# Column-chunked W2 loading and hi/lo splitting, with the prologues of ACT and DVE re-interleaved and per-chunk waits for the second layer

A Trainium2 kernel in raw Bass, reviewed for correctness before it was run.

## The reference

~~~python
import numpy as np
import jax
import jax.numpy as jnp
def _softmax(x, axis=-1):
    return jax.nn.softmax(x, axis=axis)
def _gelu(x):
    return jax.nn.gelu(x, approximate=True)
def _silu(x):
    return jax.nn.silu(x)
def _sigmoid(x):
    return jax.nn.sigmoid(x)
def _layernorm(x, axis=-1, eps=1e-05):
    m = jnp.mean(x, axis=axis, keepdims=True)
    v = jnp.var(x, axis=axis, keepdims=True)
    return (x - m) / jnp.sqrt(v + eps)
def _scatter_add(tgt, idx, src, axis=0):
    return tgt.at[idx].add(src)
def _segment_sum(src, seg, n):
    return jax.ops.segment_sum(src, seg, n)
kernel_name = 'mk_rec_standalone_d1_rec_r8_a02c5e'
def setup_inputs(seed: int=0):
    np.random.seed(seed)
    _w = jnp.asarray
    def _rec_inputs():
        import jax
        import jax.numpy as jnp
        _rk = jax.random.key(seed)
        r_d_onehot = jax.random.bernoulli(jax.random.fold_in(_rk, 1), 0.1429, (1024, 7)).astype(jnp.float32)
        r_cat_b_ix = jax.random.randint(jax.random.fold_in(_rk, 2), (1024,), 9, 9999, jnp.int32)
        r_hvb_ix = jnp.stack([jax.random.randint(jax.random.fold_in(jax.random.fold_in(_rk, 3), 0), (1024,), 34, 49994, jnp.int32), jax.random.randint(jax.random.fold_in(jax.random.fold_in(_rk, 3), 1), (1024,), 31, 49999, jnp.int32), jax.random.randint(jax.random.fold_in(jax.random.fold_in(_rk, 3), 2), (1024,), 7, 6250, jnp.int32), jax.random.randint(jax.random.fold_in(jax.random.fold_in(_rk, 3), 3), (1024,), 5, 49901, jnp.int32), jax.random.randint(jax.random.fold_in(jax.random.fold_in(_rk, 3), 4), (1024,), 13, 49967, jnp.int32), jax.random.randint(jax.random.fold_in(jax.random.fold_in(_rk, 3), 5), (1024,), 7, 6249, jnp.int32), jax.random.randint(jax.random.fold_in(jax.random.fold_in(_rk, 3), 6), (1024,), 3, 49969, jnp.int32), jax.random.randint(jax.random.fold_in(jax.random.fold_in(_rk, 3), 7), (1024,), 11, 49979, jnp.int32)], axis=1)
        r_hvf_ix = jnp.stack([jax.random.randint(jax.random.fold_in(jax.random.fold_in(_rk, 4), 0), (1024,), 9, 49998, jnp.int32), jax.random.randint(jax.random.fold_in(jax.random.fold_in(_rk, 4), 1), (1024,), 41, 49957, jnp.int32), jax.random.randint(jax.random.fold_in(jax.random.fold_in(_rk, 4), 2), (1024,), 10, 49996, jnp.int32), jax.random.randint(jax.random.fold_in(jax.random.fold_in(_rk, 4), 3), (1024,), 18, 49972, jnp.int32), jax.random.randint(jax.random.fold_in(jax.random.fold_in(_rk, 4), 4), (1024,), 4, 49975, jnp.int32), jax.random.randint(jax.random.fold_in(jax.random.fold_in(_rk, 4), 5), (1024,), 1, 49949, jnp.int32), jax.random.randint(jax.random.fold_in(jax.random.fold_in(_rk, 4), 6), (1024,), 2, 49935, jnp.int32), jax.random.randint(jax.random.fold_in(jax.random.fold_in(_rk, 4), 7), (1024,), 32, 6249, jnp.int32)], axis=1)
        r_hvb_top = 0.00241105 + 0.999324 * jax.random.normal(jax.random.fold_in(_rk, 5), (1024, 256), jnp.float32)
        r_hvf_top = -0.00245836 + 0.999122 * jax.random.normal(jax.random.fold_in(_rk, 6), (1024, 256), jnp.float32)
        return (r_d_onehot, r_cat_b_ix, r_hvb_ix, r_hvf_ix, r_hvb_top, r_hvf_top)
    r_d_onehot, r_cat_b_ix, r_hvb_ix, r_hvf_ix, r_hvb_top, r_hvf_top = _rec_inputs()
    def _L0_rec_setup():
        import jax, jax.numpy as jnp
        import numpy as np
        B, NNZ = (256, 8)
        CAT_V, HVEC_V = (1250, 6250)
        SYN, SEM = (128, 256)
        HIDDEN, OUT = (1024, 1250)
        def _multi_hot(ix, vocab):
            rows = jnp.arange(ix.shape[0])[:, None]
            return jnp.zeros((ix.shape[0], vocab), dtype=jnp.float32).at[rows, ix].set(1.0)
        key = jax.random.key(seed)
        ks = jax.random.split(key, 12)
        d_onehot = jax.nn.one_hot(jax.random.randint(ks[0], (B,), 0, 7), 7, dtype=jnp.float32)
        cat_b_ix = jax.random.randint(ks[1], (B,), 0, CAT_V)
        hvb_ix = jax.random.randint(ks[2], (B, NNZ), 0, HVEC_V)
        hvf_ix = jax.random.randint(ks[3], (B, NNZ), 0, HVEC_V)
        hvb_top = jax.random.normal(ks[4], (B, SEM), dtype=jnp.float32)
        hvf_top = jax.random.normal(ks[5], (B, SEM), dtype=jnp.float32)
        cat_embeds = jax.random.normal(ks[6], (CAT_V, SYN), dtype=jnp.float32) * 0.02
        hvec_embeds = jax.random.normal(ks[7], (HVEC_V, SEM), dtype=jnp.float32) * 0.02
        in_dim = 7 + SYN + 2 * SEM
        W1 = jax.random.normal(ks[8], (HIDDEN, in_dim), dtype=jnp.float32) / np.sqrt(in_dim)
        b1 = jnp.zeros((HIDDEN,), dtype=jnp.float32)
        W2 = jax.random.normal(ks[9], (OUT, HIDDEN), dtype=jnp.float32) / np.sqrt(HIDDEN)
        b2 = jnp.zeros((OUT,), dtype=jnp.float32)
        return {'d_onehot': d_onehot, 'cat_b_ix': cat_b_ix, 'hvb_ix': hvb_ix, 'hvf_ix': hvf_ix, 'hvb_top': hvb_top, 'hvf_top': hvf_top, 'cat_embeds': cat_embeds, 'hvec_embeds': hvec_embeds, 'W1': W1, 'b1': b1, 'W2': W2, 'b2': b2}
    _L0_rec_all = _L0_rec_setup()
    _L0_rec_in = {k: v for k, v in _L0_rec_all.items() if k in ('cat_embeds', 'hvec_embeds', 'W1', 'b1', 'W2', 'b2')}
    del _L0_rec_all
    return {'r_d_onehot': r_d_onehot, 'r_cat_b_ix': r_cat_b_ix, 'r_hvb_ix': r_hvb_ix, 'r_hvf_ix': r_hvf_ix, 'r_hvb_top': r_hvb_top, 'r_hvf_top': r_hvf_top, 'L0_rec_cat_embeds': _L0_rec_in['cat_embeds'], 'L0_rec_hvec_embeds': _L0_rec_in['hvec_embeds'], 'L0_rec_W1': _L0_rec_in['W1'], 'L0_rec_b1': _L0_rec_in['b1'], 'L0_rec_W2': _L0_rec_in['W2'], 'L0_rec_b2': _L0_rec_in['b2']}
def reference(r_d_onehot, r_cat_b_ix, r_hvb_ix, r_hvf_ix, r_hvb_top, r_hvf_top, L0_rec_cat_embeds, L0_rec_hvec_embeds, L0_rec_W1, L0_rec_b1, L0_rec_W2, L0_rec_b2):
    import jax
    import jax.numpy as jnp
    def _L0_rec_ref(d_onehot, cat_b_ix, hvb_ix, hvf_ix, hvb_top, hvf_top, cat_embeds, hvec_embeds, W1, b1, W2, b2):
        import jax, jax.numpy as jnp
        import numpy as np
        B, NNZ = (256, 8)
        CAT_V, HVEC_V = (1250, 6250)
        SYN, SEM = (128, 256)
        HIDDEN, OUT = (1024, 1250)
        def _multi_hot(ix, vocab):
            rows = jnp.arange(ix.shape[0])[:, None]
            return jnp.zeros((ix.shape[0], vocab), dtype=jnp.float32).at[rows, ix].set(1.0)
        cat_b_embed = cat_embeds[cat_b_ix]
        hvb_mat = _multi_hot(hvb_ix, hvec_embeds.shape[0])
        hvf_mat = _multi_hot(hvf_ix, hvec_embeds.shape[0])
        hvb_embed = hvb_mat @ hvec_embeds + hvb_top
        hvf_embed = hvf_mat @ hvec_embeds + hvf_top
        x = jnp.concatenate([cat_b_embed, hvb_embed, hvf_embed, d_onehot], axis=1)
        x = jax.nn.relu(x @ W1.T + b1)
        x = x @ W2.T + b2
        return jax.nn.log_softmax(x, axis=1)
    y = _L0_rec_ref(r_d_onehot, r_cat_b_ix, r_hvb_ix, r_hvf_ix, r_hvb_top, r_hvf_top, L0_rec_cat_embeds, L0_rec_hvec_embeds, L0_rec_W1, L0_rec_b1, L0_rec_W2, L0_rec_b2)
    return y
_drawn_inputs = setup_inputs
def setup_inputs(seed=0):
    import zlib
    import numpy as np
    out = dict(_drawn_inputs(seed))
    spreads = {'L0_rec_b1': (0.0, 0.8), 'L0_rec_b2': (0.0, 0.581)}
    factors = {'r_d_onehot': 8.0, 'L0_rec_cat_embeds': 64.0, 'L0_rec_hvec_embeds': 23.5}
    for name, (base, spread) in spreads.items():
        noise = np.random.default_rng([zlib.crc32(name.encode()), seed]).standard_normal(out[name].shape)
        drawn = base * np.exp(spread * noise) if base else spread * noise
        out[name] = jnp.asarray(drawn.astype(out[name].dtype))
    for name, factor in factors.items():
        out[name] = (out[name] * factor).astype(out[name].dtype)
    return out
~~~

## The kernel before

This version passed the check below.

~~~python
import concourse.bass as bass
from concourse import mybir
from contextlib import ExitStack
F32, F32R, I32, BF16 = mybir.dt.float32, mybir.dt.float32r, mybir.dt.int32, mybir.dt.bfloat16
ALU = mybir.AluOpType
ACT = mybir.ActivationFunctionType
AX = mybir.AxisListType
P = 128
BATCH, NNZ = 1024, 8
SYN, SEM = 128, 256
CAT_V, HVEC_V = 1250, 6250
HIDDEN, OUT = 1024, 1250
NDIR = 7
TILES = BATCH // P
NIX = 2 * NNZ + 1
XK = (SYN + 2 * SEM) // P
HK = HIDDEN // P
NC1 = 512
NCH = 3
CW = 418
OUTP = NCH * CW
TAIL = NDIR + 1
LO_ROW = 64
TAILK = LO_ROW + TAIL
MARK = 8192.0
PADB = -3.0e38
XA = SYN + SEM
SLOTS = NNZ + 1
def build(nc, ix_d, oneh_d, hvb_top, hvf_top, cat_tab, hvec_tab, w1t, w1tail_d, w2t, b2_d, out):
    with ExitStack() as ctx:
        def sb(name, shape, dt=F32):
            return ctx.enter_context(nc.sbuf_tensor(name, shape, dt))
        def pb(name, shape):
            return ctx.enter_context(nc.psum_tensor(name, shape, F32))
        def sem(name):
            return ctx.enter_context(nc.semaphore(name))
        w1_hi = sb("w1_hi", [P, XK, HIDDEN], F32R)
        w1_lo = sb("w1_lo", [P, XK, HIDDEN], F32R)
        w1_tail = sb("w1_tail", [TAILK, HIDDEN], F32R)
        w2_hi = sb("w2_hi", [P, HK, OUTP], F32R)
        w2_lo = sb("w2_lo", [P, HK, OUTP], F32R)
        b2_all = sb("b2_all", [P, OUTP])
        identity = sb("identity", [P, P])
        rows = sb("rows", [P, 3, OUTP])
        ix_raw = sb("ix_raw", [P, TILES, NIX], I32)
        ix_f = sb("ix_f", [P, TILES, NIX])
        ix_neg = sb("ix_neg", [P, TILES, NIX])
        ix_key = sb("ix_key", [P, TILES, NIX])
        ix_sort = sb("ix_sort", [P, TILES, 2 * NNZ])
        ix_bad = sb("ix_bad", [P, TILES, 2 * NNZ])
        ix_dup = sb("ix_dup", [P, TILES, 2, NNZ])
        ix_all = sb("ix_all", [P, TILES, NIX], I32)
        ix_now = sb("ix_now", [P, 2, NIX], I32)
        w1_tail_raw = sb("w1_tail_raw", [TAILK, HIDDEN])
        got = [sb("got_b", [P, SLOTS * SEM]), sb("got_f", [P, SLOTS * SEM])]
        got_cat = sb("got_cat", [P, SYN])
        x_sum = sb("x_sum", [P, 2, XK * P])
        x_hi = sb("x_hi", [P, XK * P], F32R)
        x_lo = sb("x_lo", [P, XK * P], F32R)
        oneh = sb("oneh", [TAILK, BATCH])
        x_tail = sb("x_tail", [TAILK, 2, P], F32R)
        h_act = sb("h_act", [P, HIDDEN])
        h_hi = sb("h_hi", [P, 2, HIDDEN], F32R)
        h_lo = sb("h_lo", [P, 2, HIDDEN], F32R)
        exps = sb("exps", [P, OUTP], BF16)
        maxes = sb("maxes", [P, 2, NCH])
        neg_max = sb("neg_max", [P, 2])
        exp_sum = sb("exp_sum", [P, 2])
        log_sum = sb("log_sum", [P, 2])
        turned = pb("turned", [P, 2 * NC1])
        hid = pb("hid", [P, HIDDEN])
        logit = pb("logit", [P, NCH, NC1])
        ix_loaded, ix_step = sem("ix_loaded"), sem("ix_step")
        ix_staged = [sem("ix_staged0"), sem("ix_staged1")]
        cat_free = [sem("cat_free0"), sem("cat_free1")]
        oneh_loaded, tails_clear = sem("oneh_loaded"), sem("tails_clear")
        row_loaded = [sem(f"row_loaded{i}") for i in range(3)]
        b2_loaded = sem("b2_loaded")
        pads_set, ident_zero, ident_done = sem("pads_set"), sem("ident_zero"), sem("ident_done")
        w_hi_done, w_lo_done = sem("w_hi_done"), sem("w_lo_done")
        tail_w_loaded, tail_w_done = sem("tail_w_loaded"), sem("tail_w_done")
        zeroed = [[sem(f"zeroed_{g}{u}") for u in range(2)] for g in "bf"]
        top_loaded = [sem("top_b_loaded"), sem("top_f_loaded")]
        gathered = [sem("gathered_b"), sem("gathered_f")]
        cat_gathered, cat_copied = sem("cat_gathered"), sem("cat_copied")
        summed = [sem("summed_b"), sem("summed_f")]
        x_turned, x_hi_done, x_lo_done = ([sem(f"{n}_{part}") for part in "ab"]
                                          for n in ("x_turned", "x_hi_done", "x_lo_done"))
        tail_hi_done, tail_lo_done = sem("tail_hi_done"), sem("tail_lo_done")
        hid_done, act_done = sem("hid_done"), sem("act_done")
        h_turned, h_hi_done, h_lo_done = sem("h_turned"), sem("h_hi_done"), sem("h_lo_done")
        logit_done = [sem(f"logit_done{c}") for c in range(NCH)]
        bank_free = [sem(f"bank_free{c}") for c in range(NCH)]
        row_free = [sem("row_free0"), sem("row_free1")]
        max_done, exp_done, log_done = sem("max_done"), sem("exp_done"), sem("log_done")
        result_done = sem("result_done")
        stored = [sem("stored0"), sem("stored1")]
        parts = [(slice(0, XA), slice(0, XA)), (slice(XA, XK * P), slice(NC1, NC1 + XK * P - XA))]
        pieces = [(w1t[k * P:(k + 1) * P, :], HIDDEN, w1_hi[:, k, :], w1_lo[:, k, :]) for k in range(XK)]
        pieces += [(w2t[k * P:(k + 1) * P, :], OUT, w2_hi[:, k, 0:OUT], w2_lo[:, k, 0:OUT]) for k in range(HK)]
        block = ctx.enter_context(nc.Block())
        @block.sync
        def _(sp):
            def load_piece(n):
                src, width, _, _ = pieces[n]
                sp.dma_start(rows[:, n % 3, 0:width], src).then_inc(row_loaded[n % 3], 16)
            sp.dma_start(ix_raw[:], ix_d).then_inc(ix_loaded, 16)
            for n in range(3):
                load_piece(n)
            sp.wait_ge(tails_clear, 2)
            for at in (0, 32, LO_ROW):
                sp.dma_start(w1_tail_raw[at:at + TAIL, :], w1tail_d).then_inc(tail_w_loaded, 16)
                sp.dma_start(oneh[at:at + TAIL, :], oneh_d).then_inc(oneh_loaded, 16)
            for g, top in enumerate((hvb_top, hvf_top)):
                sp.dma_start(got[g][:, NNZ * SEM:], top[0:P, :]).then_inc(top_loaded[g], 16)
            for n in range(3, len(pieces)):
                sp.wait_ge(w_lo_done, n - 2)
                load_piece(n)
            sp.dma_start(b2_all[:, 0:OUT], b2_d.to_broadcast([P, OUT])).then_inc(b2_loaded, 16)
            def load_tops(t):
                for g, top in enumerate((hvb_top, hvf_top)):
                    sp.wait_ge(summed[g], t)
                    sp.dma_start(got[g][:, NNZ * SEM:], top[bass.ds(t * P, P), :]).then_inc(top_loaded[g], 16)
            def store(t, u):
                sp.wait_ge(result_done, t + 1)
                sp.dma_start(out[bass.ds(t * P, P), :], rows[:, u, 0:OUT]).then_inc(stored[u], 16)
            def free_row(i, u):
                sp.wait_ge(stored[u], 16 * i)
                sp.sem_inc(row_free[u], 1)
            load_tops(1)
            for t in range(2):
                load_tops(t + 2)
                store(t, t)
            with sp.Fori(1, TILES // 2 - 1) as i:
                for u in range(2):
                    free_row(i, u)
                    load_tops(2 * i + u + 2)
                    store(2 * i + u, u)
            for u in range(2):
                free_row(TILES // 2 - 1, u)
                store(TILES - 2 + u, u)
            for u in range(2):
                sp.wait_ge(stored[u], 16 * (TILES // 2))
        @block.gpsimd
        def _(pool):
            for g in range(2):
                pool.memset(got[g][:, 0:NNZ * SEM], 0.0).then_inc(zeroed[g][0], 1)
            pool.memset(identity[:], 0.0).then_inc(ident_zero, 1)
            pool.wait_ge(ident_zero, 1)
            pool.affine_select(out=identity[:], in_=identity[:], compare_op=ALU.not_equal, fill=1.0, base=0,
                               pattern=[[-1, P]], channel_multiplier=1).then_inc(ident_done, 1)
            last_hvec, last_cat = pool.to_reg(HVEC_V - 1), pool.to_reg(CAT_V - 1)
            def gather(n, u):
                pool.wait_ge(ix_loaded, 16)
                pool.wait_ge(ix_staged[u], n)
                pool.wait_ge(cat_free[u], n)
                pool.indirect_dma_start(
                    out=got_cat[:], out_offset=None, in_=cat_tab,
                    in_offset=bass.IndirectOffsetOnAxis(ap=ix_now[:, u, NIX - 1:NIX], axis=0),
                    bounds_check=last_cat, oob_is_err=False).then_inc(cat_gathered, 16)
                for g in range(2):
                    pool.wait_ge(ix_loaded, 16)
                    pool.wait_ge(zeroed[g][u], n)
                    for j in range(NNZ):
                        at = g * NNZ + j
                        pool.indirect_dma_start(
                            out=got[g][:, j * SEM:(j + 1) * SEM], out_offset=None, in_=hvec_tab,
                            in_offset=bass.IndirectOffsetOnAxis(ap=ix_now[:, u, at:at + 1], axis=0),
                            bounds_check=last_hvec, oob_is_err=False).then_inc(gathered[g], 16)
            with pool.Fori(1, TILES // 2 + 1) as n:
                for u in range(2):
                    gather(n, u)
        @block.scalar
        def _(act):
            act.preload_act_table_set("natural_log_exp_and_others")
            def zero(g, t, u):
                act.wait_ge(summed[g], t)
                act.memzero(got[g][:, 0:NNZ * SEM]).then_inc(zeroed[g][u], 1)
            def tail_hi(t, u):
                act.copy(x_tail[:, u, :], oneh[:, bass.ds(t * P, P)]).then_inc(tail_hi_done, 1)
            def x_high(part, t):
                cols, bank = parts[part]
                act.wait_ge(x_turned[part], t + 1)
                act.copy(x_hi[:, cols], turned[:, bank]).then_inc(x_hi_done[part], 1)
            def relu(t):
                act.wait_ge(hid_done, t + 1)
                act.activation(h_act[:], hid[:], ACT.Relu).then_inc(act_done, 1)
            def h_high(t, u):
                for half in range(2):
                    act.wait_ge(h_turned, 2 * t + half + 1)
                    act.copy(h_hi[:, u, half * NC1:(half + 1) * NC1],
                             turned[:, half * NC1:(half + 1) * NC1]).then_inc(h_hi_done, 1)
            def softmax_sum(t, u):
                act.wait_ge(max_done, t + 1)
                act.activation(exps[:], rows[:, u, :], ACT.Exp, bias=neg_max[:, u:u + 1],
                               accum_out=exp_sum[:, u:u + 1]).then_inc(exp_done, 1)
                act.wait_ge(exp_done, t + 1)
                act.activation(log_sum[:, u:u + 1], exp_sum[:, u:u + 1], ACT.Ln).then_inc(log_done, 1)
            def split_high(n):
                act.wait_ge(row_loaded[n % 3], 16 * (n // 3 + 1))
                act.copy(pieces[n][2], rows[:, n % 3, 0:pieces[n][1]]).then_inc(w_hi_done, 1)
            for n in range(3):
                split_high(n)
            act.wait_ge(tail_w_loaded, 48)
            act.copy(w1_tail[:], w1_tail_raw[:]).then_inc(tail_w_done, 1)
            act.wait_ge(oneh_loaded, 48)
            tail_hi(0, 0)
            for n in range(3, XK):
                split_high(n)
            x_high(0, 0)
            zero(0, 1, 1)
            for n in range(XK, XK + 4):
                split_high(n)
            x_high(1, 0)
            zero(1, 1, 1)
            for n in range(XK + 4, XK + HK):
                split_high(n)
            relu(0)
            zero(0, 2, 0)
            h_high(0, 0)
            def step(t, u, more):
                x_high(0, t + 1)
                x_high(1, t + 1)
                tail_hi(t + 1, 1 - u)
                if more:
                    zero(1, t + 2, u)
                relu(t + 1)
                if more:
                    zero(0, t + 3, 1 - u)
                h_high(t + 1, 1 - u)
                softmax_sum(t, u)
            with act.Fori(0, TILES // 2 - 1) as i:
                for u in range(2):
                    step(2 * i + u, u, True)
            step(TILES - 2, 0, False)
            softmax_sum(TILES - 1, 1)
        @block.vector
        def _(dve):
            steps = [0]
            def link(ins):
                steps[0] += 1
                ins.then_inc(ix_step, 1)
                dve.wait_ge(ix_step, steps[0])
            HV = 2 * NNZ
            dve.memset(w1_tail_raw[:], 0.0).then_inc(tails_clear, 1)
            dve.memset(oneh[:], 0.0).then_inc(tails_clear, 1)
            dve.memset(b2_all[:, OUT:], PADB).then_inc(pads_set, 1)
            dve.memset(w2_hi[:, :, OUT:].bitcast(F32), 0.0).then_inc(pads_set, 1)
            dve.memset(w2_lo[:, :, OUT:].bitcast(F32), 0.0).then_inc(pads_set, 1)
            for free in (cat_free[0], *bank_free, *row_free):
                dve.sem_inc(free, 1)
            def prepare(t0, t1):
                raw, f, neg, key = (x[:, t0:t1, :] for x in (ix_raw, ix_f, ix_neg, ix_key))
                link(dve.tensor_copy(f, raw))
                dve.tensor_scalar(neg[:, :, 0:HV], f[:, :, 0:HV], 0.0, float(HVEC_V), ALU.is_lt, ALU.mult)
                link(dve.tensor_scalar(neg[:, :, HV:], f[:, :, HV:], 0.0, float(CAT_V), ALU.is_lt, ALU.mult))
                link(dve.tensor_tensor(f, f, neg, ALU.add))
                dve.tensor_scalar(ix_all[:, t0:t1, HV:], f[:, :, HV:], 0.0, float(CAT_V - 1), ALU.max, ALU.min)
                link(dve.tensor_scalar(neg[:, :, 0:HV], f[:, :, 0:HV], 1.0, None, ALU.add))
                link(dve.scalar_tensor_tensor(out=key[:, :, 0:HV], in0=f[:, :, 0:HV], scalar=float(HVEC_V - 1),
                                              in1=neg[:, :, 0:HV], op0=ALU.is_le, op1=ALU.mult))
                for t in range(t0, t1):
                    for g in range(2):
                        last = dve.max(ix_sort[:, t, g * NNZ:(g + 1) * NNZ], ix_key[:, t, g * NNZ:(g + 1) * NNZ])
                link(last)
                sort, bad = (x[:, t0:t1, :].rearrange("p t (g j) -> p (t g) j", g=2) for x in (ix_sort, ix_bad))
                dup = ix_dup[:, t0:t1, :, :].rearrange("p t g j -> p (t g) j")
                dve.tensor_scalar(bad, sort, 0.0, MARK, ALU.is_le, ALU.mult)
                link(dve.tensor_tensor(dup[:, :, 1:], sort[:, :, 1:], sort[:, :, :NNZ - 1], ALU.is_equal))
                dve.tensor_scalar(sort, sort, 0.0, -1.0, ALU.max, ALU.add)
                link(dve.scalar_tensor_tensor(out=bad[:, :, 1:], in0=dup[:, :, 1:], scalar=MARK,
                                              in1=bad[:, :, 1:], op0=ALU.mult, op1=ALU.add))
                link(dve.tensor_tensor(ix_all[:, t0:t1, 0:HV], ix_sort[:, t0:t1, :], ix_bad[:, t0:t1, :], ALU.add))
            def stage(t, u):
                dve.tensor_copy(ix_now[:, u, :], ix_all[:, bass.ds(t, 1), :]
                                .rearrange("p a n -> p (a n)")).then_inc(ix_staged[u], 1)
            def sum_rows(g, t, u):
                dve.wait_ge(gathered[g], 16 * NNZ * (t + 1))
                dve.wait_ge(top_loaded[g], 16 * (t + 1))
                at = SYN + g * SEM
                dve.tensor_reduce(x_sum[:, u, at:at + SEM], got[g][:].rearrange("p (s d) -> p d s", s=SLOTS),
                                  AX.X, ALU.add).then_inc(summed[g], 1)
            def take_cat(t, u):
                dve.wait_ge(cat_gathered, 16 * (t + 1))
                dve.tensor_copy(x_sum[:, u, 0:SYN], got_cat[:]).then_inc(cat_copied, 1)
                dve.wait_ge(cat_copied, t + 1)
                dve.sem_inc(cat_free[1 - u], 1)
            def x_low(part, t):
                cols, bank = parts[part]
                dve.wait_ge(x_hi_done[part], t + 1)
                dve.tensor_tensor(x_lo[:, cols], turned[:, bank], x_hi[:, cols].bitcast(F32),
                                  ALU.subtract).then_inc(x_lo_done[part], 1)
            def tail_low(t, u):
                dve.wait_ge(tail_hi_done, t + 1)
                dve.tensor_tensor(x_tail[LO_ROW:TAILK, u, :], oneh[LO_ROW:TAILK, bass.ds(t * P, P)],
                                  x_tail[LO_ROW:TAILK, u, :].bitcast(F32), ALU.subtract).then_inc(tail_lo_done, 1)
            def h_low(t, u):
                for half in range(2):
                    cols = slice(half * NC1, (half + 1) * NC1)
                    dve.wait_ge(h_hi_done, 2 * t + half + 1)
                    dve.tensor_tensor(h_lo[:, u, cols], turned[:, cols], h_hi[:, u, cols].bitcast(F32),
                                      ALU.subtract).then_inc(h_lo_done, 1)
            def take_logits(c, now, u):
                dve.wait_ge(logit_done[c], now)
                cols = slice(c * CW, (c + 1) * CW)
                dve.tensor_tensor_reduce(rows[:, u, cols], logit[:, c, 0:CW], b2_all[:, cols], 1.0, -3.4e38,
                                         ALU.add, ALU.max, maxes[:, u, c:c + 1]).then_inc(bank_free[c], 1)
            def row_max(t, u):
                for c in range(NCH):
                    dve.wait_ge(bank_free[c], t + 2)
                dve.tensor_reduce(neg_max[:, u:u + 1], maxes[:, u, :], AX.X, ALU.max,
                                  negate=True).then_inc(max_done, 1)
            def result(t, u):
                dve.wait_ge(log_done, t + 1)
                dve.tensor_scalar(rows[:, u, 0:OUT], rows[:, u, 0:OUT], neg_max[:, u:u + 1], log_sum[:, u:u + 1],
                                  ALU.add, ALU.subtract).then_inc(result_done, 1)
            def split_low(n):
                dve.wait_ge(w_hi_done, n + 1)
                _, width, high, low = pieces[n]
                dve.tensor_tensor(low, rows[:, n % 3, 0:width], high.bitcast(F32), ALU.subtract)\
                   .then_inc(w_lo_done, 1)
            dve.wait_ge(ix_loaded, 16)
            prepare(0, 1)
            stage(0, 0)
            prepare(1, TILES)
            stage(1, 1)
            for n in range(3):
                split_low(n)
            dve.wait_ge(tail_w_done, 1)
            dve.tensor_tensor(w1_tail[32:32 + TAIL, :], w1_tail_raw[32:32 + TAIL, :],
                              w1_tail[32:32 + TAIL, :].bitcast(F32), ALU.subtract).then_inc(tail_w_done, 1)
            tail_low(0, 0)
            for n in range(3, XK):
                split_low(n)
            take_cat(0, 0)
            sum_rows(0, 0, 0)
            split_low(XK)
            x_low(0, 0)
            for n in range(XK + 1, XK + 4):
                split_low(n)
            sum_rows(1, 0, 0)
            x_low(1, 0)
            for n in range(XK + 4, XK + HK):
                split_low(n)
            take_cat(1, 1)
            sum_rows(0, 1, 1)
            h_low(0, 0)
            def step(t, u, i, more):
                now = t + 1
                dve.wait_ge(row_free[u], i + 1)
                dve.wait_ge(x_turned[0], now)
                if more:
                    stage(t + 2, u)
                dve.wait_ge(b2_loaded, 16)
                take_logits(0, now, u)
                x_low(0, t + 1)
                sum_rows(1, t + 1, 1 - u)
                dve.wait_ge(b2_loaded, 16)
                take_logits(1, now, u)
                x_low(1, t + 1)
                tail_low(t + 1, 1 - u)
                if more:
                    take_cat(t + 2, u)
                    sum_rows(0, t + 2, u)
                h_low(t + 1, 1 - u)
                dve.wait_ge(b2_loaded, 16)
                take_logits(2, now, u)
                row_max(t, u)
                result(t, u)
            with dve.Fori(0, TILES // 2 - 1) as i:
                for u in range(2):
                    step(2 * i + u, u, i, True)
            step(TILES - 2, 0, TILES // 2 - 1, False)
            last = TILES - 1
            dve.wait_ge(row_free[1], TILES // 2)
            for c in range(NCH):
                take_logits(c, last + 1, 1)
            row_max(last, 1)
            result(last, 1)
        @block.tensor
        def _(pe):
            def turn_x(part, t, u):
                cols, bank = parts[part]
                pe.wait_ge(summed[part], t + 1)
                if part == 0:
                    pe.wait_ge(cat_copied, t + 1)
                for k in range((cols.stop - cols.start) // P):
                    last = pe.transpose(turned[:, bank.start + k * P:bank.start + (k + 1) * P],
                                        x_sum[:, u, cols.start + k * P:cols.start + (k + 1) * P], identity[:])
                last.then_inc(x_turned[part], 1)
            def first_layer(part, t, u):
                pe.wait_ge(x_hi_done[part], t + 1)
                pe.wait_ge(x_lo_done[part], t + 1)
                if part == 0:
                    pe.wait_ge(tail_lo_done, t + 1)
                blocks = parts[part][0]
                for n in range(HIDDEN // NC1):
                    cols = slice(n * NC1, (n + 1) * NC1)
                    if part == 0:
                        pe.matmul(hid[:, cols], x_tail[:, u, :], w1_tail[:, cols], start=True, stop=False)
                    for k in range(blocks.start // P, blocks.stop // P):
                        xs = slice(k * P, (k + 1) * P)
                        pe.matmul(hid[:, cols], x_hi[:, xs], w1_hi[:, k, cols], start=False, stop=False)
                        pe.matmul(hid[:, cols], x_hi[:, xs], w1_lo[:, k, cols], start=False, stop=False)
                        last = pe.matmul(hid[:, cols], x_lo[:, xs], w1_hi[:, k, cols],
                                         start=False, stop=k == XK - 1)
                if part == 1:
                    last.then_inc(hid_done, 1)
            def turn_h(t):
                pe.wait_ge(act_done, t + 1)
                for k in range(HK):
                    ins = pe.transpose(turned[:, k * P:(k + 1) * P], h_act[:, k * P:(k + 1) * P], identity[:])
                    if k % (HK // 2) == HK // 2 - 1:
                        ins.then_inc(h_turned, 1)
            def second_layer(c, t, u, k0=0, k1=HK):
                if k0 == 0:
                    pe.wait_ge(bank_free[c], t + 1)
                cols = slice(c * CW, (c + 1) * CW)
                for k in range(k0, k1):
                    if c == 0 and k % (HK // 2) == 0:
                        pe.wait_ge(h_hi_done, 2 * t + 1 + k // (HK // 2))
                        pe.wait_ge(h_lo_done, 2 * t + 1 + k // (HK // 2))
                    ks = slice(k * P, (k + 1) * P)
                    pe.matmul(logit[:, c, 0:CW], h_hi[:, u, ks], w2_hi[:, k, cols], start=k == 0, stop=False)
                    pe.matmul(logit[:, c, 0:CW], h_hi[:, u, ks], w2_lo[:, k, cols], start=False, stop=False)
                    last = pe.matmul(logit[:, c, 0:CW], h_lo[:, u, ks], w2_hi[:, k, cols],
                                     start=False, stop=k == HK - 1)
                if k1 == HK:
                    last.then_inc(logit_done[c], 1)
            pe.wait_ge(ident_done, 1)
            turn_x(0, 0, 0)
            pe.wait_ge(w_lo_done, 3)
            pe.wait_ge(tail_w_done, 2)
            first_layer(0, 0, 0)
            turn_x(1, 0, 0)
            pe.wait_ge(w_lo_done, XK)
            first_layer(1, 0, 0)
            turn_h(0)
            pe.wait_ge(w_lo_done, XK + HK)
            pe.wait_ge(pads_set, 3)
            def step(t, u):
                second_layer(0, t, u)
                turn_x(0, t + 1, 1 - u)
                second_layer(1, t, u)
                turn_x(1, t + 1, 1 - u)
                second_layer(2, t, u, 0, 3)
                first_layer(0, t + 1, 1 - u)
                first_layer(1, t + 1, 1 - u)
                second_layer(2, t, u, 3, 5)
                turn_h(t + 1)
                second_layer(2, t, u, 5, HK)
            with pe.Fori(0, TILES // 2 - 1) as i:
                for u in range(2):
                    step(2 * i + u, u)
            step(TILES - 2, 0)
            for c in range(NCH):
                second_layer(c, TILES - 1, 1)
def kernel(r_d_onehot, r_cat_b_ix, r_hvb_ix, r_hvf_ix, r_hvb_top, r_hvf_top, L0_rec_cat_embeds,
           L0_rec_hvec_embeds, L0_rec_W1, L0_rec_b1, L0_rec_W2, L0_rec_b2):
    import numpy as np
    import concourse.bacc as bacc
    from concourse.bass_utils import run_bass_kernel_spmd as run
    ix = np.concatenate([np.asarray(r_hvb_ix), np.asarray(r_hvf_ix), np.asarray(r_cat_b_ix)[:, None]], axis=1)
    ix = ix.reshape(TILES, P, NIX).transpose(1, 0, 2)
    w1t = np.asarray(L0_rec_W1).T
    embedded = SYN + 2 * SEM
    ins = {
        "ix": ix,
        "oneh": np.concatenate([np.asarray(r_d_onehot).T, np.ones((1, BATCH), np.float32)], axis=0),
        "hvb_top": r_hvb_top,
        "hvf_top": r_hvf_top,
        "cat_tab": L0_rec_cat_embeds,
        "hvec_tab": L0_rec_hvec_embeds,
        "w1t": w1t[:embedded],
        "w1tail": np.concatenate([w1t[embedded:], np.asarray(L0_rec_b1)[None, :]], axis=0),
        "w2t": np.asarray(L0_rec_W2).T,
        "b2": np.asarray(L0_rec_b2)[None, :],
    }
    nc = bacc.Bacc("TRN2", target_bir_lowering=False, num_devices=1)
    arrays, args = {}, []
    for name, a in ins.items():
        a = np.ascontiguousarray(a)
        arrays[name + "_dram"] = a
        args.append(nc.dram_tensor(name + "_dram", a.shape, mybir.dt.from_np(a.dtype), kind="ExternalInput").ap())
    args.append(nc.dram_tensor("out_dram", (BATCH, OUT), F32, kind="ExternalOutput").ap())
    build(nc, *args)
    return run(nc, [arrays], core_ids=[0]).results[0]["out_dram"]
~~~

## The change

The second-layer weights are loaded and split into high and low parts by output chunk instead of by full-width row block. The first chunk of logits can then start as soon as its own columns are ready. Each staged piece packs up to three 128-row blocks of one 418-column chunk into a row buffer, and the tensor engine waits per chunk on `w_lo_done`. The first tile's ReLU, hidden transpose and hidden split move ahead of the last weight pieces, so that weight preparation overlaps with compute.

~~~diff
--- before.py
+++ after.py
@@ -95,16 +95,26 @@
         max_done, exp_done, log_done = sem("max_done"), sem("exp_done"), sem("log_done")
         result_done = sem("result_done")
         stored = [sem("stored0"), sem("stored1")]
         parts = [(slice(0, XA), slice(0, XA)), (slice(XA, XK * P), slice(NC1, NC1 + XK * P - XA))]
-        pieces = [(w1t[k * P:(k + 1) * P, :], HIDDEN, w1_hi[:, k, :], w1_lo[:, k, :]) for k in range(XK)]
-        pieces += [(w2t[k * P:(k + 1) * P, :], OUT, w2_hi[:, k, 0:OUT], w2_lo[:, k, 0:OUT]) for k in range(HK)]
+        W2_BLOCKS = 3
+        pieces = [(w1t[k * P:(k + 1) * P, :].unsqueeze(1), w1_hi[:, k:k + 1, :], w1_lo[:, k:k + 1, :])
+                  for k in range(XK)]
+        for c in range(NCH):
+            at, to = c * CW, min((c + 1) * CW, OUT)
+            for k in range(0, HK, W2_BLOCKS):
+                end = min(k + W2_BLOCKS, HK)
+                pieces.append((w2t[k * P:end * P, at:to].rearrange("(k p) c -> p k c", p=P),
+                               w2_hi[:, k:end, at:to], w2_lo[:, k:end, at:to]))
+        CHUNK_PIECES = (len(pieces) - XK) // NCH
+        def piece_row(n):
+            blocks, width = pieces[n][1].shape[1:]
+            return rows[:, n % 3, 0:blocks * width].rearrange("p (k c) -> p k c", k=blocks)
         block = ctx.enter_context(nc.Block())
         @block.sync
         def _(sp):
             def load_piece(n):
-                src, width, _, _ = pieces[n]
-                sp.dma_start(rows[:, n % 3, 0:width], src).then_inc(row_loaded[n % 3], 16)
+                sp.dma_start(piece_row(n), pieces[n][0]).then_inc(row_loaded[n % 3], 16)
             sp.dma_start(ix_raw[:], ix_d).then_inc(ix_loaded, 16)
             for n in range(3):
                 load_piece(n)
             sp.wait_ge(tails_clear, 2)
@@ -197,28 +207,28 @@
                 act.wait_ge(exp_done, t + 1)
                 act.activation(log_sum[:, u:u + 1], exp_sum[:, u:u + 1], ACT.Ln).then_inc(log_done, 1)
             def split_high(n):
                 act.wait_ge(row_loaded[n % 3], 16 * (n // 3 + 1))
-                act.copy(pieces[n][2], rows[:, n % 3, 0:pieces[n][1]]).then_inc(w_hi_done, 1)
+                act.copy(pieces[n][1], piece_row(n)).then_inc(w_hi_done, 1)
             for n in range(3):
                 split_high(n)
             act.wait_ge(tail_w_loaded, 48)
             act.copy(w1_tail[:], w1_tail_raw[:]).then_inc(tail_w_done, 1)
             act.wait_ge(oneh_loaded, 48)
             tail_hi(0, 0)
-            for n in range(3, XK):
+            for n in range(3, XK + 1):
                 split_high(n)
             x_high(0, 0)
             zero(0, 1, 1)
-            for n in range(XK, XK + 4):
+            for n in range(XK + 1, XK + 5):
                 split_high(n)
             x_high(1, 0)
             zero(1, 1, 1)
-            for n in range(XK + 4, XK + HK):
+            relu(0)
+            h_high(0, 0)
+            for n in range(XK + 5, len(pieces)):
                 split_high(n)
-            relu(0)
             zero(0, 2, 0)
-            h_high(0, 0)
             def step(t, u, more):
                 x_high(0, t + 1)
                 x_high(1, t + 1)
                 tail_hi(t + 1, 1 - u)
@@ -315,10 +325,10 @@
                 dve.tensor_scalar(rows[:, u, 0:OUT], rows[:, u, 0:OUT], neg_max[:, u:u + 1], log_sum[:, u:u + 1],
                                   ALU.add, ALU.subtract).then_inc(result_done, 1)
             def split_low(n):
                 dve.wait_ge(w_hi_done, n + 1)
-                _, width, high, low = pieces[n]
-                dve.tensor_tensor(low, rows[:, n % 3, 0:width], high.bitcast(F32), ALU.subtract)\
+                _, high, low = pieces[n]
+                dve.tensor_tensor(low, piece_row(n), high.bitcast(F32), ALU.subtract)\
                    .then_inc(w_lo_done, 1)
             dve.wait_ge(ix_loaded, 16)
             prepare(0, 1)
             stage(0, 0)
@@ -335,17 +345,21 @@
             take_cat(0, 0)
             sum_rows(0, 0, 0)
             split_low(XK)
             x_low(0, 0)
-            for n in range(XK + 1, XK + 4):
+            for n in range(XK + 1, XK + 3):
                 split_low(n)
             sum_rows(1, 0, 0)
+            split_low(XK + 3)
             x_low(1, 0)
-            for n in range(XK + 4, XK + HK):
+            split_low(XK + 4)
+            h_low(0, 0)
+            for n in range(XK + 5, XK + 7):
                 split_low(n)
             take_cat(1, 1)
             sum_rows(0, 1, 1)
-            h_low(0, 0)
+            for n in range(XK + 7, len(pieces)):
+                split_low(n)
             def step(t, u, i, more):
                 now = t + 1
                 dve.wait_ge(row_free[u], i + 1)
                 dve.wait_ge(x_turned[0], now)
@@ -413,8 +427,9 @@
                     if k % (HK // 2) == HK // 2 - 1:
                         ins.then_inc(h_turned, 1)
             def second_layer(c, t, u, k0=0, k1=HK):
                 if k0 == 0:
+                    pe.wait_ge(w_lo_done, XK + (c + 1) * CHUNK_PIECES)
                     pe.wait_ge(bank_free[c], t + 1)
                 cols = slice(c * CW, (c + 1) * CW)
                 for k in range(k0, k1):
                     if c == 0 and k % (HK // 2) == 0:
@@ -435,9 +450,8 @@
             turn_x(1, 0, 0)
             pe.wait_ge(w_lo_done, XK)
             first_layer(1, 0, 0)
             turn_h(0)
-            pe.wait_ge(w_lo_done, XK + HK)
             pe.wait_ge(pads_set, 3)
             def step(t, u):
                 second_layer(0, t, u)
                 turn_x(0, t + 1, 1 - u)
~~~

## The check

The check is the build for the chip, then a run in the instruction-level simulator with its race detector on. The run must end, and the outputs must be finite and agree with the reference within bounds. The ways it can end:

A. it passes
B. a data race: two accesses to the same memory (SBUF, PSUM or DRAM) that nothing orders, a PSUM bank conflict among them
C. a semaphore race: a wait that different increments can meet, or an increment or clear that is not ordered with a wait and can change what the wait sees
D. deadlock or hang: instructions wait on each other for ever, whether the build finds the cycle, the simulator stops, or the run times out
E. NaN or inf turns up in an output or on the way
F. wrong values: finite, but they differ from the reference by more than the check allows
G. a read of memory that was never written or still holds another tile's data, or an access out of bounds
H. the build refuses the kernel: no space, an operand or instruction that the hardware rules do not allow, or a check of the builder such as low-precision accumulation
I. the chip stops the program with an error

## The review, before the run

**Pieces and shapes.** There are 5 W1 pieces and 3 chunks × 3 k-groups (0–3, 3–6, 6–8), so 14 pieces and `CHUNK_PIECES` = 3.
- The largest piece is 3 × 418 = 1254 = `OUTP`, so it exactly fits a row. Chunk 2 is 414 wide, and 3 × 414 = 1242.
- Source `(k p) c -> p k c` and destination `p (k c) -> p k c` agree, and partitions stay in dim 0.
- Every (k, column) of `w2_hi` and `w2_lo` below 1250 is written once. The pad columns 1250–1253 keep their memset and `pads_set`.

**Weight readiness.** `pe.wait_ge(w_lo_done, XK + (c + 1) * CHUNK_PIECES)` gives 8, 11 and 14. Chunk c uses pieces 5–7, 8–10 and 11–13, so the thresholds match. `split_low` waits on `w_hi_done`, so the ACT writes are covered too. Later trips meet the same constants at 14. PE may read chunk 0 while ACT and DVE write other columns of the same tensors. Those strided regions interleave but share no bytes.

**Row staging.** Load n waits `w_lo_done` ≥ n−2, which means piece n−3 has been split by both engines. `row_loaded[n % 3]` thresholds 16·(n//3+1) hold for 14 pieces.

**Deadlock trace.**
- ACT runs high 3–5, `x_high(0)`, high 6–9, `x_high(1)`, `relu`, `h_high`, high 10–13.
- DVE runs low 3–4, `sum_rows(0)`, low 5, `x_low(0)`, low 6–7, `sum_rows(1)`, low 8, `x_low(1)`, low 9, `h_low`, low 10–11, `take_cat(1,1)`, `sum_rows(0,1,1)`, low 12–13.
- High 9 needs load 9, which needs low 6. Low 6 follows `x_low(0)`, whose `x_high(0)` is already past.
- `x_high(1)` needs `sum_rows(1,0,0)`, which needs only high 7.
- `h_low` needs `relu(0)`, whose first layer needs `w_lo_done` ≥ 5 and `x_low(1)`.
- Load 13 needs low 10. SP therefore reaches `load_tops(1)` before DVE blocks on it in `sum_rows(0,1,1)`.
- `zero(0,2,0)` waits `summed[0]` ≥ 2, which does not depend on high 13. No cycle was found.

**Prologue PSUM.** `h_low` still follows `h_hi_done`. PE rewrites `turned` only after `second_layer(0)` has waited for both halves of `h_hi_done` and `h_lo_done`. ACT and DVE therefore do not share a bank at once, and `hid` is unchanged.

**Least trusted place: `rows[:, 0]` passing from staging to logits.** Piece 12 sits in row 0 and is read by `split_low(12)`. `take_logits(0, 1, 0)` then writes `rows[:, 0, 0:418]`.
- Before, the PE wait for all 13 low pieces, followed by `logit_done`, gave a semaphore path between the two.
- Now `logit_done[0]` implies only low pieces up to 9 (`w_lo_done` ≥ 8, plus `h_lo_done`). `b2_loaded` implies low 10, and `row_free[0]` was granted at the start.
- ACT's read and the DMA write of that row are still ordered before DVE, through `w_hi_done`.
- What remains is a write-after-read on one engine. DVE's in-order stream orders it, with `split_low(13)` and `stage(2, 0)` in between.
- The Trainium skill's VectorE page reports stale results for same-engine read-after-write. It reports no such hazard for a later write after an earlier read.
- A detector that demands a completion wait even here would report a race. Nothing in the old kernel settles this, because its Vector dependences within buffers were all semaphore-ordered.
- Row 1 is safe: t=1 follows `logit_done[2]`, which implies 14 low pieces.

**Semaphores.** `w_lo_done` has one incrementing engine and monotone waits. The `zeroed`, `cat_free` and `top_loaded` counts are unchanged, since the moves keep every increment.

**Numerics and initialisation.** The split arithmetic, the accumulation order over k and the fp32r operands are the same. Both matmul operands are written before use.

**Build.** The ACT and DVE operands are ordinary two-free-dim patterns with matching shapes, starting at partition 0.

Chances: A 58, B 33, C 1, D 2, E 1, F 1, G 1, H 3, I 0.

Forecast: A

## The result

The version failed with a data race.

~~~text
RaceCondition: Single-core race (core 0)
WRITE(rows) without proper synchronization with prior op READ(rows) which is DVE instruction #71, but this WRITE is only synchronized with DVE instructions through #69.
Prior Instruction I-516 : DVE TensorTensor wait:S[w_hi_done]>=13 out=[dt.float32r@w2_lo_set+4598:[[10032, 128], [1254, 3], [1, 414]]] in=[dt.float32@rows_set:[[3762, 128], [1, 1242]], dt.float32@w2_hi_set+4598:[[10032, 128], [1254, 3], [1, 414]]] op=AluOpType.subtract  update:S[w_lo_done]++1
Current Instruction I-543 : DVE TENSOR_TENSOR_REDUCE_ADD_MAX wait:S[logit_done0]>=R[DVE_tmp_529] out=[dt.float32@rows_set:[[3762, 128], [1, 418]], dt.float32@maxes_set:[[6, 128], [1, 1]]] in=[dt.float32@logit_set:[[1536, 128], [1, 418]], dt.float32@b2_all_set:[[1254, 128], [1, 418]], -340000000000000000000000000000000000000, 1] isa_opcode=174 verify=True op_name=TENSOR_TENSOR_REDUCE_ADD_MAX rd1_en=True subdim=0 shape=CustomDveShape.TTSS imm2=0.0 row=1 perf_max=0 stateful=False 
~~~

## The repair

A later version passed the same check. Against the failing version:

~~~diff
--- before.py
+++ after.py
@@ -359,6 +359,7 @@
             sum_rows(0, 1, 1)
             for n in range(XK + 7, len(pieces)):
                 split_low(n)
+            dve.wait_ge(w_lo_done, len(pieces))
             def step(t, u, i, more):
                 now = t + 1
                 dve.wait_ge(row_free[u], i + 1)
~~~

## Why

**The fault.** The change removed the semaphore path that ordered the last read of staging row 0 before the first logit write to that row. Nothing took its place except Vector program order, which the race detector does not accept as ordering.

**The read.** The prior instruction in the message waits `w_hi_done>=13`, so it is `split_low(12)`. Its output offset agrees: 4598 = 3 × 1254 + 836, which is row block 3 at the first column of chunk 2. `piece_row(12)` lies in row 12 % 3 = 0, and the read covers 1242 columns from offset 0 of `rows`.

**The write.** The current instruction is `take_logits(0, now, u)` with u = 0, which writes `rows[:, 0, 0:418]`. The unsatisfied case is trip i = 0, t = 0. By later trips the tensor engine has passed its wait for 14.

**The tick numbers.** The Vector data instructions before the loop can be counted from 1:
- 5 memsets, 14 instructions in `prepare(0, 1)`, one `stage`, 26 in `prepare(1, TILES)` and one `stage` make 47.
- Continuing in code order, the second `h_low` half is #66, and `split_low(10)` and `split_low(11)` are #67 and #68.
- The copy in `take_cat(1, 1)` is #69, `sum_rows(0, 1, 1)` is #70, `split_low(12)` is #71 and `split_low(13)` is #72.

What the write has waited for by then is this:
- `logit_done[0]` ≥ 1 carries the PE wait `XK + (c + 1) * CHUNK_PIECES` = 8 and the waits on `h_lo_done` up to 2, so it reaches #66.
- `b2_loaded` follows the SP wait before load 13, `w_lo_done` ≥ 11, so it reaches #67.
- `take_cat(1, 1)` makes the Vector engine wait on its own `cat_copied` ≥ 2, which reaches #69.

The highest is #69, exactly as printed. The read at #71 is not covered.

**Why the old version passed.** `pe.wait_ge(w_lo_done, XK + HK)` stood before any `second_layer`. Every `logit_done` therefore implied that all 13 low splits were complete, including the last one in row 0. That wait looked like a weight-readiness wait only, but it also released the `rows` buffer for logits. Lowering chunk 0 to 8 kept weight readiness correct and dropped the release.

By the same count `take_logits(1, now, u)` on that trip is covered only to #70, through `x_low(0, 1)`. It writes columns 418–835 of the same row, so it would be exposed too. No run shows this: the tool printed one race only. Chunk 2 waits for 14 and is covered. Row 1 is first overwritten at t = 1, after the PE wait for 14.

**The repair.** The single added line, `dve.wait_ge(w_lo_done, len(pieces))`, makes the Vector engine wait for 14. `split_low` is the only incrementer of that semaphore, and all 14 calls precede the wait in the same stream, so it cannot deadlock. It completes #72 and everything before it, so both `take_logits(0)` and `take_logits(1)` are ordered behind the reads.

This is a real completion edge and not a suppression of the check. It restores the buffer release on the engine that needs it and leaves the per-chunk PE waits in place. The diff contains nothing else.

The runs do not show what the added wait costs in time.

## On a chip

Harm on a chip looks unlikely, and no run here shows any. Two Vector instructions (`split_low(13)` and `stage(2, 0)`) stand between the read and the write, and the Trainium skill's page "VectorE: DVE Perf Modes" reports that for a same-engine read-after-write one intervening Vector instruction already removed the stale result. That page measures no write-after-read between two instructions, so the conclusion is inferred from it and from the code order.

## The review in hindsight

The review found the exact pair: piece 12 in row 0, the lost path through the old PE wait for 13, and the new `logit_done[0]` that implies only part of the splits. It then chose A over B (58 to 33) on one step: "What remains is a write-after-read on one engine. DVE's in-order stream orders it".

That step assumed that program order on one engine counts as ordering for the check. The support offered was that the skill page "reports no such hazard for a later write after an earlier read", but a missing measurement is not an ordering.

The review also wrote that "Nothing in the old kernel settles this, because its Vector dependences within buffers were all semaphore-ordered." That observation pointed the other way. The passing version offered no Vector dependence resting on program order alone. Its `link` helper makes the Vector engine wait on its own increments, and it places such a wait before `dve.tensor_scalar(sort, sort, 0.0, -1.0, ALU.max, ALU.add)` overwrites `sort`.

A smaller omission is that the self-wait in `take_cat` reaches past low 10, to #69. It does not change the conclusion.

## What to carry to other kernels

When one wait for everything is split into smaller waits for parts, list every buffer that the old wait released, as well as the data it announced. Staging memory that is reused for something else may depend on it. For each reuse, find the highest completed instruction that semaphores prove, counting the engine's waits on its own increments. If the last reader lies beyond that, the race detector can object even when reader and writer share one in-order engine, as it did here. In this kernel a wait for the full count of the reader's own semaphore, placed on the writing engine before the first reuse, removed the report.
